# A change to a kernel

A Trainium2 kernel in Tile. Each change is traced through the code before it is run; then its result is given, and at the end why.

## The inputs

From the reference program:

~~~python
kernel_name = 'mk_gps_d1_gnn_r32_6e814c'
~~~

The reference program's inputs, by name, type and shape:

~~~text
x: float32 [3125, 256]
src: int32 [50000]
dst: int32 [50000]
L0_gnn_W: float32 [8, 256, 256]
L0_gnn_att_src: float32 [8, 256]
L0_gnn_att_dst: float32 [8, 256]
L0_gnn_bias_gat: float32 [8, 256]
L0_gnn_gate_weights: float32 [8]
L0_gnn_ln_gamma: float32 [256]
L0_gnn_ln_beta: float32 [256]
L0_gnn_Wo: float32 [256, 256]
L0_gnn_bo: float32 [256]
L0_mix_w_norm1: float32 [256]
L0_mix_w_qkv: float32 [256, 768]
L0_mix_w_out: float32 [256, 256]
L0_mix_b_out: float32 [256]
L0_mix_w_norm2: float32 [256]
L0_ffn_gate_w: float32 [256, 16]
L0_ffn_gate_b: float32 [16]
L0_ffn_w1: float32 [16, 256, 512]
L0_ffn_b1: float32 [16, 512]
L0_ffn_w2: float32 [16, 512, 256]
L0_ffn_b2: float32 [16, 256]
L0_ffn_gamma: float32 [256]
L0_ffn_beta: float32 [256]
~~~

## The kernel

This version passes the check below. Parts that the changes do not touch are left out, as marked.

~~~python
import math
from contextlib import ExitStack
import numpy as np
import concourse.bass as bass
import concourse.tile as tile
from concourse import mybir
from concourse._compat import with_exitstack
F32 = mybir.dt.float32
F16 = mybir.dt.float16
BF16 = mybir.dt.bfloat16
I32 = mybir.dt.int32
U16 = mybir.dt.uint16
AF = mybir.ActivationFunctionType
ALU = mybir.AluOpType
AX = mybir.AxisListType
PSUM = bass.MemoryType.PSUM
DRAM = bass.MemoryType.DRAM
N = 3125
D = 256
H = 8
E = 50000
P = 128
NT = 25
NPAD = NT * P
ROW = 528
F8 = mybir.dt.float8e4
ER, EC = 125, 400
SPAD = 32
SLEN = 51328
NX = 16
FF = 512
CAPX = NT * P
NI = 64
TMID = 1562
FROW = D + 3
BIGF = 1e30
WS = 64.0
GC = 8
LASTW = 6
CUTS = ((16, 8, 4), (256, 4, 7), (N, 2, 16))
def _windows(sig=4.0):
    wins, a = [], 0
    for end, c, _ in CUTS:
        while a < end:
            b = a + 1
            while b < end:
                m = E * (math.sqrt((b + 1) / N) - math.sqrt(a / N))
                if m + sig * math.sqrt(m) + (b + 1 - a) > P * c:
                    break
                b += 1
            wins.append((a, b - a, c))
            a = b
    return wins
def _groups(wins, most, least=0):
    out = []
    if least:
        wins, out = wins[:-least], [wins[-least:]]
    k = -(-len(wins) // most)
    cut = [len(wins) * i // k for i in range(k + 1)]
    return [wins[i:j] for i, j in zip(cut, cut[1:])] + out
class Plan:
    def __init__(self):
        wins = _windows()
        hg = []
        for _, c, most in CUTS[:-1]:
            hg += _groups([w for w in wins if w[2] == c], most)
        tw = [w for w in wins if w[2] == 2]
        k = -(-(len(tw) - LASTW) // CUTS[-1][2])
        size = [(len(tw) - LASTW) * (i + 1) // k - (len(tw) - LASTW) * i // k for i in range(k)] + [LASTW]
        self.groups = list(hg)
        for i, n in enumerate(size):
            if i % 2:
                self.groups.append(tw[:n])
                tw = tw[n:]
            else:
                self.groups.append(tw[-n:][::-1])
                tw = tw[:-n]
        left = {t: min(P, N - t * P) for t in range(NT)}
        self.order, self.low = [], {}
        for gi, g in enumerate(self.groups):
            for (n0, nw, _) in g:
                for n in range(n0, n0 + nw):
                    self.low.setdefault(n // P, gi > len(hg) and (gi - len(hg)) % 2 == 1)
                    left[n // P] -= 1
                    if left[n // P] == 0:
                        self.order.append(n // P)
        nodes = np.zeros((P, NT, 4), np.float32)
        p = np.arange(P)
        for t in range(NT):
            n = t * P + p
            nodes[:, t, 0] = np.where(n < N, n, 1e6)
        nodes[:, :, 2] = 1e6
        rows = np.zeros((NT, 3, 2, P), np.float32)
        rows[:, 1] = 1.0
        rows[:, 2, 1] = np.where(np.arange(NPAD).reshape(NT, P) < N, 0.0, 1e5)
        for (n0, nw, c) in wins:
            for j in range(nw):
                t, q = divmod(n0 + j, P)
                rows[t, 2, 1, q] = j
                nodes[q, t, 2] = c * P
            t, q = divmod(n0, P)
            for tt, k in ((t, 1), (t + 1, 0)):
                if tt < NT:
                    rows[tt, 0, k, q] = 1.0
                    rows[tt, 1, k, q] = 0.0
        self.rows = rows
        self.nodes = nodes
        self.jb, self.jb_at, self.jw = [], {}, []
        self.lanes = [len(g) * H for g in self.groups]
        self.kts = []
        for gi, g in enumerate(self.groups):
            lo, hi = min(w[0] for w in g), max(w[0] + w[1] for w in g)
            kts = list(range(lo // P, (hi - 1) // P + 1))
            self.kts.append(kts)
            for kt in kts:
                m = np.zeros((P, P), np.float16)
                mw = np.zeros((P, 16), np.float16)
                for w, (n0, nw, c) in enumerate(g):
                    for j in range(nw):
                        t, q = divmod(n0 + j, P)
                        if t == kt:
                            m[q, w * H:(w + 1) * H] = j + 1
                            mw[q, w] = 1.0
                self.jb_at[gi, kt] = len(self.jb)
                self.jb.append(m)
                self.jw.append(mw)
        self.jb = np.ascontiguousarray(np.stack(self.jb, 1))
        self.jw = np.ascontiguousarray(np.stack(self.jw, 1))
        self.batches = []
        cur, tiles = [], 0
        for gi, g in enumerate(self.groups):
            n = sum(w[2] for w in g)
            if tiles + n > P or gi in (1, len(hg)):
                self.batches.append(cur)
                cur, tiles = [], 0
            cur.append((gi, tiles))
            tiles += n
        self.batches.append(cur)
        nb = len(self.batches)
        self.tcol = np.zeros((P, nb, 2), np.float32)
        self.selt, self.selt_at = [], []
        for b, gs in enumerate(self.batches):
            kts = {}
            for gi, base in gs:
                i = base
                for (n0, nw, c) in self.groups[gi]:
                    kt = n0 // P
                    for cc in range(c):
                        m = kts.setdefault(kt, np.zeros((P, P), np.float16))
                        m[n0 - kt * P, i] = 1.0
                        self.tcol[i, b, 0] = P * cc
                        self.tcol[i, b, 1] = n0 - 1
                        i += 1
            self.selt_at.append([(kt, len(self.selt) + k) for k, kt in enumerate(sorted(kts))])
            self.selt += [kts[kt] for kt in sorted(kts)]
        self.selt = np.ascontiguousarray(np.stack(self.selt, 1))
        r = np.arange(P)
        self.bm = np.zeros((P, P + 4), np.float32)
        self.bm[:, :P] = r[:, None] // 32 == r[None, :] // 32
        self.bm[:, P:] = r[:, None] // 32 == np.arange(4)[None, :]
        self.tri = np.ascontiguousarray(np.concatenate(
            [r[:, None] < r[None, :], np.ones((P, P))], 1).astype(np.float16))
PLAN = Plan()
CONSTS = {
    "c_nodes": PLAN.nodes,
    "c_rows": PLAN.rows,
    "c_jb": PLAN.jb,
    "c_jw": PLAN.jw,
    "c_tcol": PLAN.tcol,
    "c_selt": PLAN.selt,
    "c_bm": PLAN.bm,
    "c_tri": PLAN.tri,
}
def bc(ap, n=P):
    return bass.AP(tensor=ap.tensor, offset=ap.offset, ap=[[0, n]] + [list(d) for d in ap.ap])
class Kern:
    def __init__(self, ctx, tc, A, out, dbg=None):
        self.ctx, self.tc, self.nc, self.A, self.out = ctx, tc, tc.nc, A, out
        self.uid = 0
    def pool(self, name, bufs=1, space=None, ctx=None, side=None):
        kw = {} if space is None else {"space": space}
        if side is not None:
            kw["side"] = side
        if space is not DRAM:
            kw["reuse_waits"] = "tile"
        return (ctx or self.ctx).enter_context(self.tc.tile_pool(name=name, bufs=bufs, **kw))
    def t(self, pool, shape, dt, tag, bufs=None):
        self.uid += 1
        kw = {} if bufs is None else {"bufs": bufs}
        return pool.tile(list(shape), dt, tag=tag, name=f"{tag}_{self.uid}", **kw)
    def iotaf(self, pool, shape, pattern, base, mult, tag):
        r = self.t(pool, shape, F32, tag)
        self.nc.gpsimd.iota(r, pattern=pattern, base=base, channel_multiplier=mult,
                            allow_small_or_imprecise_dtypes=True)
        return r
    def rsqrt(self, pool, out, v):
        nc = self.nc
        shp = list(v.shape)
        yi = self.t(pool, shp, I32, "rs_i")
        nc.vector.tensor_scalar(yi, v.bitcast(I32), 1, None, ALU.logical_shift_right)
        y = self.t(pool, shp, F32, "rs_y")
        nc.vector.tensor_scalar(y.bitcast(I32), yi, -1.0, float(0x5F3759DF), ALU.mult, ALU.add)
        t = self.t(pool, shp, F32, "rs_t")
        for i in range(3):
            nc.vector.tensor_mul(t, y, y)
            nc.vector.scalar_tensor_tensor(t, t, -0.5, v, ALU.mult, ALU.mult)
            nc.vector.scalar_tensor_tensor(out if i == 2 else y, t, 1.5, y, ALU.add, ALU.mult)
    def split(self, hi, lo, src):
        nc = self.nc
        nc.scalar.activation(hi, src, AF.Copy)
        nc.vector.tensor_tensor(lo, src, hi, ALU.subtract)
    def three(self, ps, lh, rh, first=True, last=True):
        n = len(lh)
        k = 0
        for (l, r) in zip(lh, rh):
            for (i, j) in ((0, 0), (0, 1), (1, 0)):
                self.nc.tensor.matmul(ps, lhsT=l[i], rhs=r[j], start=(first and k == 0),
                                      stop=(last and k == 3 * n - 1))
                k += 1
    def rows3(self, name, parts, scale):
        nc, sp = self.nc, self.sp
        n = sum(p[1] for p in parts)
        r = self.t(sp, [1, n], F32, "row_" + name)
        at = 0
        for ap, k, mem in parts:
            if mem:
                nc.sync.dma_start(r[:, at:at + k], ap[None, :])
            else:
                nc.vector.tensor_copy(r[:, at:at + k], ap)
            at += k
        if scale != 1.0:
            nc.vector.tensor_scalar(r, r, scale, None, ALU.mult)
        out = self.t(self.cp, [3, n], F16, "rows_" + name)
        for k in range(3):
            h = self.t(sp, [1, n], F16, f"row_{name}{k}")
            nc.vector.tensor_copy(h, r)
            if k < 2:
                nc.vector.tensor_tensor(r, r, h, ALU.subtract)
            nc.sync.dma_start(out[k:k + 1], h)
        return out
    def addrow(self, ps, m, row, start, stop, scaled=False):
        one = self.one64 if scaled else self.one3
        self.nc.tensor.matmul(ps, lhsT=one[:, :m], rhs=row, start=start, stop=stop)
    def consts(self):
        nc = self.nc
        cp = self.cp = self.pool("const")
        jp = self.t(cp, [P, P], I32, "jp")
        nc.gpsimd.iota(jp, pattern=[[1, P]], base=0, channel_multiplier=-1)
        self.id16 = self.t(cp, [P, P], F16, "id16")
        nc.vector.tensor_scalar(self.id16, jp, 0.0, None, ALU.is_equal)
        self.id32 = self.t(cp, [P, P], F32, "id32")
        nc.vector.tensor_scalar(self.id32, jp, 0.0, None, ALU.is_equal)
        self.iota = self.t(cp, [P, 1024], F16, "iota")
        nc.gpsimd.iota(self.iota, pattern=[[1, 1024]], base=0, channel_multiplier=0,
                       allow_small_or_imprecise_dtypes=True)
        self.ones32 = self.t(cp, [P, P], F32, "ones32")
        nc.vector.memset(self.ones32, 1.0)
        self.one3 = self.t(cp, [3, P], F16, "one3")
        nc.vector.memset(self.one3, 1.0)
        self.one64 = self.t(cp, [3, P], F16, "one64")
        nc.vector.memset(self.one64, WS)
        self.pcol = self.iotaf(cp, [P, 3], [[0, 3]], 0, 1, "pcol")
        nc.vector.tensor_scalar(self.pcol[:, 1:2], self.pcol[:, 0:1], float(NPAD), None, ALU.add)
        nc.vector.tensor_scalar(self.pcol[:, 2:3], self.pcol[:, 1:2], -1.0, None, ALU.mult)
        self.nodes = self.t(cp, [P, NT, 4], F32, "nodes")
        nc.sync.dma_start(self.nodes, self.A["c_nodes"])
        self.tcol = self.t(cp, list(PLAN.tcol.shape), F32, "tcol")
        nc.sync.dma_start(self.tcol, self.A["c_tcol"])
        self.jw = self.t(cp, list(PLAN.jw.shape), F16, "jw")
        nc.sync.dma_start(self.jw, self.A["c_jw"])
    def gate(self):
        nc, A = self.nc, self.A
        sp = self.sp
        g = self.t(sp, [P, H], F32, "gw")
        nc.sync.dma_start(g, bc(A["L0_gnn_gate_weights"]))
        m = self.t(sp, [P, 1], F32, "gm")
        nc.vector.tensor_reduce(m, g, AX.X, ALU.max)
        nc.vector.tensor_scalar(g, g, m, None, ALU.subtract)
        s = self.t(sp, [P, 1], F32, "gs")
        nc.scalar.activation(g, g, AF.Exp)
        nc.vector.tensor_reduce(s, g, AX.X, ALU.add)
        nc.vector.reciprocal(s, s)
        self.gw = self.t(self.cp, [P, H], F32, "gwn")
# ... lines 284 to 300 left out
    def weights(self):
# ... lines 302 to 311 left out
        U = self.t(self.psZ, [P, 2, H, 2], F32, "psZ")
# ... lines 313 to 391 left out
    def tables(self):
        dp = self.dp
        self.tab = self.t(dp, [N, ROW], F16, "tab")
        self.xn32 = self.t(dp, [NPAD, D], F32, "xn32")
        self.xTd = self.t(dp, [NT, P, 4 * P], F16, "xTd")
        self.srcp = self.t(dp, [1, SLEN], I32, "srcp")
        self.qT = self.t(dp, [NT, P, D], F32, "qT")
        self.xf = self.t(dp, [N, FROW], F32, "xf")
        self.xb = self.t(dp, [NPAD + P, D], F32, "xb")
        self.we = [self.t(dp, [NX, P, 8 * D], F16, f"we{k}") for k in range(2)]
    def table(self):
# ... lines 403 to 406 left out
        CH = 5
        x = self.t(sp, [P, NT, D], F32, "xall")
        rest = N - (NT - 1) * P
        nc.gpsimd.memset(x[:, NT - 1], 0.0)
        for c0 in range(0, NT, CH):
            n = min(CH, NT - 1 - c0)
            (nc.sync if c0 % 2 else nc.scalar).dma_start(
                x[:, c0:c0 + n], A["x"][c0 * P:(c0 + n) * P].rearrange("(c p) d -> p c d", p=P))
        nc.sync.dma_start(x[:rest, NT - 1], A["x"][(NT - 1) * P:N])
        st = self.t(sp, [P, NT, 6], F32, "st")
        mv = self.t(sp, [P, NT, 2], F32, "mv")
# ... lines 418 to 427 left out
        for c0 in range(0, NT, CH):
            xn = x[:, c0:c0 + CH]
            for i in range(CH):
                t = c0 + i
                if i % 2:
                    nc.scalar.activation(xn[:, i], xn[:, i], AF.Identity, scale=rs[:, 0, t:t + 1], bias=nb[:, t:t + 1])
                else:
                    nc.vector.tensor_scalar(xn[:, i], xn[:, i], rs[:, 0, t:t + 1], nb[:, t:t + 1], ALU.mult, ALU.add)
            tr = self.t(self.xp, [P, CH, ROW], F16, "trow")
# ... lines 437 to 458 left out
            if full < CH:
                nc.sync.dma_start(self.tab[r0 + full * P:r1], tr[:rest, full])
            nc.sync.dma_start(self.xTd[c0:c0 + CH].rearrange("c p f -> p c f"), xT.rearrange("p c a b -> p c (a b)"))
        nc.scalar.dma_start(self.xn32.rearrange("(c p) d -> p c d", p=P), x)
# ... lines 463 to 468 left out
    def mix1(self, t):
# ... lines 470 to 498 left out
        for a in range(2):
            nc.tensor.matmul(self.kv[:, a], lhsT=qk[:m, 1, a * P:(a + 1) * P], rhs=v[:m, a],
                             start=(t == 0 and a == 0), stop=(t == NT - 1 and a == 1))
        ps = self.t(self.psA, [P, 2 * D], F32, "psA")
        for a in range(2):
# ... lines 504 to 513 left out
    def edge_rows(self):
        nc, A, sp = self.nc, self.A, self.sp
        dv = A["dst"].rearrange("(p q) -> p q", q=EC)
        dd = self.t(sp, [ER, EC + 1], I32, "dd")
        nc.sync.dma_start(dd[:, :EC], dv)
        nc.gpsimd.iota(dd[:, EC:], pattern=[[0, 1]], base=0, channel_multiplier=EC)
        dn = self.t(sp, [ER, 1], I32, "dn")
        nc.vector.memset(dn, 1000000)
        nc.sync.dma_start(dn[:ER - 1], dv[1:, 0:1])
        self.dd, self.dn = dd, dn
        self.wrow = self.t(sp, [NT, 3, 2, P], F32, "wrow")
        nc.scalar.dma_start(self.wrow, A["c_rows"])
    def edges(self):
# ... lines 527 to 553 left out
        for t in range(NT):
# ... lines 555 to 561 left out
            if t % 5 in (1, 3):
# ... lines 563 to 565 left out
                nc.vector.tensor_scalar(sgn, sgn, float(EC), 0.5, ALU.add, ALU.mult)
            else:
                nc.vector.tensor_scalar(junk, pr[:, :EC], nval[:, t:t + 1], 0.0, ALU.is_lt, ALU.add,
                                        accum_out=c2[:, t:t + 1])
# ... lines 570 to 599 left out
    def source(self):
        nc, A, sp = self.nc, self.A, self.sp
        z = self.t(sp, [8, 332], I32, "zpad")
        nc.vector.memset(z, 0)
        nc.sync.dma_start(self.srcp[:, SPAD:SPAD + E], A["src"][None, :])
        nc.sync.dma_start(self.srcp[:, 0:SPAD], z[0:1, :SPAD])
        n = SLEN - SPAD - E
        nc.sync.dma_start(self.srcp[:, SPAD + E:SLEN].rearrange("a (p q) -> (a p) q", p=8), z[:, :n // 8])
    def misfits(self):
        nc, sp = self.nc, self.sp
        bad = self.t(sp, [P, NT], F32, "bad")
        nc.vector.tensor_tensor(bad, self.mend, self.nodes[:, :, 2], ALU.is_gt)
        self.badc = self.t(self.cp, [P, 3], F32, "badc")
        nc.vector.memset(self.badc, 0.0)
        nc.vector.tensor_reduce(self.badc[:, 0:1], bad, AX.X, ALU.add)
        uo = self.t(sp, [ER, EC], F16, "unord")
        nc.vector.tensor_tensor(uo[:, :EC - 1], self.dd[:, :EC - 1], self.dd[:, 1:EC], ALU.is_gt)
        nc.vector.tensor_reduce(self.badc[:ER, 1:2], uo[:, :EC - 1], AX.X, ALU.add)
        nc.vector.tensor_tensor(self.badc[:ER, 2:3], self.dd[:, EC - 1:EC], self.dn, ALU.is_gt)
    def scan_rows(self, gi):
        nc = self.nc
        g = PLAN.groups[gi]
        L = PLAN.lanes[gi]
        cap = g[0][2] * P
        mp = self.mp
        kts = PLAN.kts[gi]
        nk = len(kts)
        k0 = PLAN.jb_at[gi, kts[0]]
        head = cap > 256
        hp, nb = (self.mh, 5) if head else (mp, 8)
        jb = self.t(hp, [P, nk, P], F16, "jb", bufs=2)
        nc.sync.dma_start(jb, self.A["c_jb"][:, k0:k0 + nk])
        oh = self.t(hp, [P, nk, cap], F8, "ohr", bufs=nb)
        for i, kt in enumerate(kts):
            a = self.t(hp, [P, cap], F16, "oha", bufs=1)
            nc.vector.tensor_scalar(a, self.iota[:, :cap], self.mst[:, kt:kt + 1], None, ALU.is_ge)
# ... lines 636 to 648 left out
    def merge_batch(self, b):
# ... lines 650 to 655 left out
        for gi, base in gs:
            self.rows[gi] = self.scan_rows(gi)
            js = self.rows[gi][2]
            g = PLAN.groups[gi]
            C = g[0][2]
            W = len(g)
# ... lines 662 to 666 left out
        lst = PLAN.selt_at[b]
        selt = self.t(mp, [P, len(lst), P], F16, "selt", bufs=1)
        nc.sync.dma_start(selt, self.A["c_selt"][:, lst[0][1]:lst[-1][1] + 1])
        ps = self.t(self.psA, [P, 2 * D], F32, "psA")
        for i, (kt, k) in enumerate(lst):
            nc.tensor.matmul(ps[:, :2], lhsT=selt[:, i], rhs=self.ohl[:, kt], start=(i == 0), stop=(i == len(lst) - 1))
        b2 = self.t(mp, [P, 2], F32, "bt2", bufs=1)
        nc.vector.tensor_copy(b2, ps[:, :2])
# ... lines 675 to 707 left out
        for gi, base in gs:
            self.tiles[gi] = (si, dl, base)
    def gather(self, gi):
        nc = self.nc
        g = PLAN.groups[gi]
        C, W = g[0][2], len(g)
        S = C * W
        si, dl, base = self.tiles[gi]
        asc = self.t(self.gp, [P, C, 2, W, H], F16, "asc", bufs=2)
        xg = []
        for s in range(S):
            if s % GC == 0:
                xg.append(self.t(self.gp, [P, GC, ROW], F16, "xg"))
            ins = nc.gpsimd.indirect_dma_start(
                out=xg[-1][:, s % GC], out_offset=None, in_=self.tab,
# ... lines 723 to 728 left out
    def terms(self, out, src):
        self.nc.scalar.activation(out, src, AF.Copy)
    def group(self, gi, xg, asc):
        nc = self.nc
        sc = self.scp
        g = PLAN.groups[gi]
        C, W = g[0][2], len(g)
        S = C * W
        L = PLAN.lanes[gi]
        cap = C * P
        kts = PLAN.kts[gi]
        nk = len(kts)
        k0, oh, js = self.rows.pop(gi)
        si, dl, base = self.tiles[gi]
        nmax = max(w[1] for w in g)
        adb = self.t(sc, [P, nk, 2, L], F16, "adb")
        for i, kt in enumerate(kts):
            nc.vector.tensor_tensor(
                adb[:, i].rearrange("p k (w h) -> p k w h", h=H),
# ... lines 748 to 751 left out
        for q in range(0, cap, 512):
            n = min(512, cap)
            ps = self.t(self.psS, [P, 512], F32, "psS")
            for i in range(nk):
                for k in range(2):
                    nc.tensor.matmul(ps[:L, :n], lhsT=adb[:, i, k], rhs=oh[:, i, q:q + n],
                                     start=(i == 0 and k == 0), stop=False)
            for c in range(q // P, (q + n) // P):
                for k in range(2):
                    nc.tensor.matmul(ps[:L, P * c - q:P * (c + 1) - q],
                                     lhsT=asc[:, c, k].rearrange("p w h -> p (w h)"), rhs=self.id16,
                                     start=False, stop=(k == 1 and c == (q + n) // P - 1))
            nc.scalar.activation(fb[:L, q:q + n], ps[:L, :n], AF.Copy, scale=0.2)
            nc.vector.tensor_tensor(eb[:L, q:q + n], ps[:L, :n], fb[:L, q:q + n], ALU.max)
# ... lines 766 to 779 left out
        al = self.t(sc, [P, C, L, 2], F16, "al")
        for c0 in range(0, C, 4):
            cn = min(4, C - c0)
            pvs = []
            for src in ((eb,) if C == 2 else (fb, eb)):
                ps = self.t(self.psS, [P, 512], F32, "psS")
                for c in range(cn):
                    nc.tensor.transpose(ps[:, c * L:(c + 1) * L], src[:L, P * (c0 + c):P * (c0 + c + 1)],
                                        self.id32[:L, :L])
                pvs.append(ps[:, :cn * L].rearrange("p (c l) -> p c l", c=cn))
            pv = pvs[-1]
            if C > 2:
# ... lines 792 to 798 left out
        nq = self.t(sc, [P, S, nmax], F16, "nq")
        nc.vector.tensor_tensor(nq, self.iota[:, None, 1:1 + nmax].to_broadcast([P, S, nmax]),
                                dl[:, base:base + S].unsqueeze(2).to_broadcast([P, S, nmax]), ALU.is_equal)
        nm = self.t(sc, [P, S, nmax], I32, "nm")
        nc.scalar.activation(nm, nq, AF.Copy, scale=-1.0)
        for w, (n0, nw, _) in enumerate(g):
            z = self.t(self.psZ, [P, 2, 256], F32, "psZ")
            nn = nw * H
            for c0 in range(0, C, 2):
# ... lines 808 to 813 left out
                for c in range(c0, c0 + 2):
                    s = w * C + c
                    x = xg[s // GC][:, s % GC]
                    for a in range(2):
                        for (xh, ph) in ((0, 0), (0, 1), (1, 0)):
                            nc.tensor.matmul(z[:, a, :nn], lhsT=x[:, xh * D + a * P:xh * D + (a + 1) * P],
                                             rhs=p16[:, c - c0, :, ph],
                                             start=(c == 0 and a == 0 and xh == 0 and ph == 0),
                                             stop=(c == C - 1 and a == 1 and xh == 1))
            lo = n0
            while lo < n0 + nw:
                t = lo // P
                hi = min(n0 + nw, (t + 1) * P)
                if t not in self.zt:
                    self.zt[t] = self.t(self.zp, [P, 2, H, P], F32, "ztl" if PLAN.low[t] else "zt",
                                        bufs=1 if PLAN.low[t] else 2)
                    self.zn[t] = 0
                    if t == NT - 1:
                        nc.vector.memset(self.zt[t][:, :, :, N - t * P:], 0.0)
                zt = self.zt[t]
                zv = z[:, :, (lo - n0) * H:(hi - n0) * H].rearrange("p a (n h) -> p a n h", h=H)
                nc.scalar.activation(zt[:, :, :, lo - t * P:hi - t * P].rearrange("p a h n -> p a n h"), zv, AF.Copy)
                self.zn[t] += hi - lo
                if self.zn[t] == min(P, N - t * P) and self.tp is not None:
                    self.project(t)
                lo = hi
            if self.merging is not None:
                for _ in range(-(-14 // W) if w < W - 1 else 99):
                    if next(self.merging, 0) == 0:
                        self.merging = None
                        break
            self.beside(-(-self.stages // (W - w)))
    def project(self, t):
        nc = self.nc
        zt = self.zt.pop(t)
        ps = self.t(self.psP, [P, D], F32, "psP")
        for a in range(2):
            for h in range(H):
                nc.tensor.matmul(ps, lhsT=zt[:, a, h], rhs=self.wg[:, a, h], start=(a == 0 and h == 0), stop=False)
        self.addrow(ps, P, self.grow, False, True)
        self.aggregated(t, ps, 1.0 / WS)
    def pairs(self, order):
        self.todo = [order[i:i + 2] for i in range(0, len(order), 2)]
        self.half, self.order = [], []
        self.ahead = []
        for _ in range(2):
            self.next_pair()
    def next_pair(self):
        if self.todo:
            ts = self.todo.pop(0)
            xx = self.t(self.rq, [P, 2, D], F32, "q_xn", bufs=3)
            for i, t in enumerate(ts):
                self.nc.sync.dma_start(xx[:, i], self.xn32[t * P:(t + 1) * P])
            cell = []
            self.ahead.append((ts, xx, cell))
            self.later.append((self.attend(ts, xx, cell), 5))
    def aggregated(self, t, agg, scale):
        nc = self.nc
        ts, xx, cell = self.ahead[0]
        if not self.half:
            self.rr = self.t(self.rq, [P, 2, D], F32, "q_r", bufs=2)
        i = len(self.half)
        assert ts[i] == t
        nc.vector.scalar_tensor_tensor(self.rr[:, i], agg, scale, xx[:, i], ALU.mult, ALU.add)
        self.half.append(t)
        if len(self.half) == len(ts):
            self.ahead.pop(0)
            self.later.append((self.token(ts, self.rr, cell), 9))
            self.half = []
            self.next_pair()
    def beside(self, n=None):
        while (n is None or n > 0) and (self.later or self.active):
            while self.later and len(self.active) < 2:
                self.active.append(self.later.pop(0)[0])
            piece = self.active.pop(0)
            self.stages -= 1
            try:
                next(piece)
                self.active.append(piece)
            except StopIteration:
                pass
            if n is not None:
                n -= 1
        if not self.later and not self.active:
            self.stages = 0
    def stats(self, pool, x, k, tag):
        nc = self.nc
        st = self.t(pool, [P, 2, 6], F32, tag + "st")
        mv = self.t(pool, [P, 2, 2], F32, tag + "mv")
        for i in range(k):
            nc.vector.bn_stats(st[:, i], x[:, i])
            nc.vector.bn_aggr(mv[:, i], st[:, i])
        return mv
    def normal(self, pool, out, x, mv, rs, k, tag):
        nc = self.nc
        nb = self.t(pool, [P, 2], F32, tag + "nb")
        nc.vector.scalar_tensor_tensor(nb[:, :k], mv[:, :k, 0], -1.0, rs[:, :k], ALU.mult, ALU.mult)
        for i in range(k):
            nc.scalar.activation(out[:, i], x[:, i], AF.Identity, scale=rs[:, i:i + 1], bias=nb[:, i:i + 1])
    def attend(self, ts, xx, cell):
        nc, tp = self.nc, self.tp
        k = len(ts)
        x = self.t(tp, [P, 2, D], F32, "kX", bufs=2)
        qT = self.t(tp, [P, 2, D], F32, "kA", bufs=2)
        for i, t in enumerate(ts):
            m = min(P, N - t * P)
            if m < P:
# ... lines 921 to 927 left out
        for i in range(k):
# ... lines 929 to 932 left out
            nc.vector.tensor_scalar(z[:, i], ps[:, :, P:P + 4], 1e-6, None, ALU.add)
            pss.append(ps)
        nc.vector.reciprocal(z[:, :k], z[:, :k])
        for i in range(k):
# ... lines 937 to 960 left out
        nc.vector.tensor_tensor(h[:, :k], h[:, :k], x[:, :k], ALU.add)
        cell.append(h)
    def token(self, ts, r, cell):
        nc, tp = self.nc, self.tp
        k = len(ts)
        ms = [min(P, N - t * P) for t in ts]
        mv = self.stats(tp, r, k, "k_a")
# ... lines 968 to 981 left out
        nc.vector.tensor_tensor(h[:, :k], h[:, :k], ps[:, :k], ALU.add)
        for i, t in enumerate(ts):
            nc.sync.dma_start(self.out[t * P:t * P + ms[i]], h[:ms[i], i])
        yield
# ... lines 986 to 1027 left out
        nc.vector.scalar_tensor_tensor(gx[:, :k, 1], w0, 1.0 / (WS * WS), gx[:, :k, 2], ALU.mult, ALU.subtract)
        for i, t in enumerate(ts):
            nc.sync.dma_start(self.xf[t * P:t * P + ms[i]], fx[:ms[i], i])
        at = len(self.order)
        self.order += ts
        o2 = self.one[:, at:at + 2]
# ... lines 1034 to 1063 left out
        nc.vector.tensor_tensor(f[:, :k], f[:, :k], pb[:, :k], ALU.add)
        for i, t in enumerate(ts):
            nc.sync.dma_start(self.xb[t * P:(t + 1) * P], f[:, i])
    def turn32(self, src, k):
        nc = self.nc
        ps = self.t(self.psA, [P, 2, D], F32, "psA")
        for i in range(k):
            for a in range(2):
                nc.tensor.transpose(ps[:, i, a * P:(a + 1) * P], src[:, i, a * P:(a + 1) * P], self.id32)
        out = self.t(self.tp, [P, 2, 2, P], F32, "kC", bufs=3)
        nc.scalar.activation(out[:, :k].rearrange("p i a b -> p i (a b)"), ps[:, :k], AF.Copy)
        return out
    def ffn_plan(self):
        nc, fp = self.nc, self.fp
        ip, row0, neg0 = (self.pcol[:, k:k + 1] for k in range(3))
        i16 = self.iota[:, :NX]
        no = len(self.order)
        CK = 5
        it = self.t(fp, [P, no, 2], F32, "f_it")
        lws = []
        for x in range(0, no, CK):
# ... lines 1085 to 1092 left out
            nc.vector.tensor_tensor(lw, self.iota[:, None, None, :P].to_broadcast([P, CK, 2, P]),
                                    rf.unsqueeze(3).to_broadcast([P, CK, 2, P]), ALU.is_equal)
            lws.append(lw)
        ci = self.t(fp, [P, NX], I32, "f_ci")
        nc.vector.tensor_scalar(ci, self.carry, float(P - 1), None, ALU.add)
# ... lines 1098 to 1155 left out
    def split_expert(self, e):
        nc, A, wp = self.nc, self.A, self.ep
        for k, (name, a) in enumerate((("L0_ffn_w1", 2), ("L0_ffn_w2", 4))):
            src = A[name][e].rearrange("(a p) f -> p a f", p=P)
            out = self.we[k][e].rearrange("p (k a f) -> p k a f", k=2, a=a)
# ... lines 1161 to 1168 left out
    def item_in(self, i):
        nc, ip = self.nc, self.ip
        ws = [self.t(ip, [P, 2, 4 * D], F16, f"i_w{k}", bufs=3) for k in range(2)]
        b1 = self.t(ip, [P, 4], F32, "i_b1", bufs=3)
        with self.tc.issue_after(self.wget[i - 3].ins if i > 2 else self.planned.ins):
            e = nc.vector.value_load(self.ei[0:1, i:i + 1], min_val=0, max_val=min(i, NX - 1))
            for w, res in zip(ws, self.wres):
                got = nc.vector.tensor_copy(w.rearrange("p k f -> p (k f)"),
                                            res[:, :min(i + 1, NX)][:, bass.ds(e, 1)].rearrange("p a f -> p (a f)"))
            self.wget.append(got)
            nc.vector.tensor_copy(b1, self.b1[:, bass.ds(e, 1)].rearrange("p a f -> p (a f)"))
        xg = self.t(ip, [P, FROW], F32, "i_xs", bufs=5)
        xs = xg[:, :D].bitcast(F16)
        self.xget.append(nc.gpsimd.indirect_dma_start(
            out=xg, out_offset=None, in_=self.xf,
            in_offset=bass.IndirectOffsetOnAxis(ap=self.toki[:, i:i + 1], axis=0)))
# ... lines 1185 to 1200 left out
    def item_out(self, i, w, hh, gx):
        nc, ip = self.nc, self.ip
        py = self.t(self.psY, [P, D], F32, "psY")
        self.three(py, [(hh[:, 0, b], hh[:, 1, b]) for b in range(4)],
                   [tuple(w[:, j, b * D:(b + 1) * D] for j in range(2)) for b in range(4)])
        g = self.t(ip, [P, 1], F32, "i_g", bufs=3)
        nc.vector.tensor_scalar(g, gx[:, 0:1], self.ef[:, i:i + 1], gx[:, 1:2], ALU.is_equal, ALU.mult)
        nc.vector.tensor_tensor(g, g, gx[:, 2:3], ALU.add)
        ys = self.t(ip, [P, D], F32, "i_ys", bufs=3)
        nc.vector.tensor_scalar(ys, py, g, None, ALU.mult)
        nc.gpsimd.indirect_dma_start(out=self.xb, out_offset=bass.IndirectOffsetOnAxis(
            ap=self.rowi[:, i:i + 1], axis=0), in_=ys, in_offset=None, compute_op=ALU.add)
# ... lines 1213 to 1235 left out
    def add_out(self, t, n, v):
        last = t + n == NT
        f = n - last
        if f:
            self.nc.gpsimd.dma_start(out=self.out[t * P:(t + f) * P].rearrange("(c p) d -> p c d", p=P), in_=v[:, :f],
                                     accum_op=ALU.add)
        if last:
            self.nc.gpsimd.dma_start(out=self.out[(NT - 1) * P:N], in_=v[:N - (NT - 1) * P, f], accum_op=ALU.add)
    def ffn(self):
        nc = self.nc
        with ExitStack() as s:
# ... lines 1247 to 1261 left out
            for i in range(NI + 1):
                cur = self.item_in(i) if i < NI else None
                if i:
                    self.item_out(i - 1, *last)
                if i % 5 == 0 and 20 < i <= 20 + NT:
                    with self.tc.issue_after(self.xget[i - 1].ins):
                        self.add_out(i - 25, 5, self.fbet[:, None, :].to_broadcast([P, 5, D]))
# ... lines 1269 to 1277 left out
    def gnn(self):
        batch_of = {gi: b for b, gs in enumerate(PLAN.batches) for gi, _ in gs}
        ng = len(PLAN.groups)
        nh = sum(g[0][2] > 2 for g in PLAN.groups)
        ahead = 1
        self.rows, self.tiles, self.zt, self.zn = {}, {}, {}, {}
        self.later, self.active, self.stages, self.v, self.tp = [], [], 0, {}, None
        self.merging = None
        with ExitStack() as s:
# ... lines 1287 to 1321 left out
            for gi in range(ng + ahead):
                if gi < ng:
                    while merged < batch_of[max(gi, 1)]:
                        merged += 1
                        with self.tc.high_priority(1000) if merged == 0 else ExitStack():
                            for _ in self.merge_batch(merged):
                                pass
# ... lines 1329 to 1331 left out
                if gi <= nh:
                    n = NT - len(mix)
                    self.later += mix[:-(-NT * (gi + 1) // (nh + 1)) - n]
                    del mix[:-(-NT * (gi + 1) // (nh + 1)) - n]
                    self.stages = 3 * len(self.later) + len(self.active)
                    if gi == 0:
                        self.beside()
                if gi > nh:
                    for _ in range(1 if gi < nh + 7 else 2):
                        if split < NX:
                            self.split_expert(split)
# ... lines 1343 to 1346 left out
                if gi >= ahead:
                    self.group(gi - ahead, *got.pop(gi - ahead))
                    if gi - ahead == nh - 1:
                        self.beside()
# ... lines 1351 to 1361 left out
                if gi > nh:
                    self.stages = sum(n for _, n in self.later) + 8 * len(self.active)
                if gi == ng:
                    self.beside()
    def flag(self):
        nc = self.nc
        with ExitStack() as s:
            pf = self.pool("psF", space=PSUM, ctx=s)
            ps = self.t(pf, [P, 3], F32, "psF")
            nc.tensor.matmul(ps, lhsT=self.ones32, rhs=self.badc, start=True, stop=True)
            f = self.t(self.cp, [P, 1], F32, "flagf")
            nc.vector.tensor_reduce(f, ps, AX.X, ALU.add)
            fi = self.t(self.cp, [P, 1], I32, "flagi")
            nc.vector.tensor_scalar(fi, f, 1.0, None, ALU.min)
        return nc.values_load(fi[0:1, 0:1], min_val=0, max_val=1)
    def general(self):
        nc, tc, A = self.nc, self.tc, self.A
        HALF, CK = NPAD // 2, 400
        agg = self.t(self.dp, [NPAD, D], F32, "agg")
        with ExitStack() as s:
# ... lines 1382 to 1399 left out
            W = self.t(g1, [P, 2, H, D], F32, "g_w")
# ... lines 1401 to 1425 left out
            with tc.For_i(0, NT, 1) as d:
# ... lines 1427 to 1451 left out
                for h in range(H):
# ... lines 1453 to 1475 left out
                    for a in range(2):
# ... lines 1477 to 1479 left out
                        nc.scalar.activation(zT, ps[:, :P], AF.Copy)
                        nc.tensor.matmul(po[:, :D], lhsT=zT, rhs=W[:, a, h], start=(h == 0 and a == 0),
                                         stop=(h == H - 1 and a == 1))
                o = self.t(g2, [P, D], F32, "g_o")
                nc.vector.tensor_copy(o, po[:, :D])
# ... lines 1485 to 1501 left out
    def run(self):
        self.consts()
        self.dp = self.pool("dram", space=DRAM)
        self.wp = self.pool("wts")
        self.gnn()
        self.ffn()
        rv = self.flag()
        with self.tc.If(rv > 0):
            self.general()
_INS = ["x", "src", "dst", "L0_gnn_W", "L0_gnn_att_src", "L0_gnn_att_dst", "L0_gnn_bias_gat",
# ... lines 1512 to 1516 left out
def body(ctx, tc, A, out):
    Kern(ctx, tc, A, out).run()
def kernel(**inputs):
# ... lines 1520 to 1527 left out
    for name, a in arrays.items():
        A[name] = nc.dram_tensor(name, a.shape, mybir.dt.from_np(a.dtype), kind="ExternalInput").ap()
    out = nc.dram_tensor("out", (N, D), F32, kind="ExternalOutput").ap()
# ... lines 1531 to 1535 left out
~~~

## The check

Each version is built for the chip and then run in the instruction-level simulator with its race detector on. The run must end, and the outputs must be finite and agree with the reference within bounds. A version can fail by a data race, a semaphore race, a deadlock, NaN or inf, wrong values, a read of memory that it has not written, or a refusal by the build. The simulator fills memory that was never written with NaN and refuses most reads of bytes that still belong to an earlier tile. Tile gives a tile its slot at its first write; tiles of one tag take their slots in the order in which the code first writes them, while other ready work may be reordered; a deadlock over slots is found when the kernel is built.

## Change 1, to the kernel above

~~~diff
--- before.py
+++ after.py
@@ -37,6 +37,7 @@
 WS = 64.0
 GC = 8
 LASTW = 6
+LASTG = 3
 CUTS = ((16, 8, 4), (256, 4, 7), (N, 2, 16))
 def _windows(sig=4.0):
     wins, a = [], 0
@@ -67,20 +68,28 @@
         tw = [w for w in wins if w[2] == 2]
         k = -(-(len(tw) - LASTW) // CUTS[-1][2])
         size = [(len(tw) - LASTW) * (i + 1) // k - (len(tw) - LASTW) * i // k for i in range(k)] + [LASTW]
+        tail = []
+        for n in size[-1 - LASTG:]:
+            tail.append(n)
+        rest = tw[sum(tail):]
+        tw = tw[:sum(tail)]
         self.groups = list(hg)
-        for i, n in enumerate(size):
+        for i, n in enumerate(size[:-1 - LASTG]):
             if i % 2:
-                self.groups.append(tw[:n])
-                tw = tw[n:]
+                self.groups.append(rest[:n])
+                rest = rest[n:]
             else:
-                self.groups.append(tw[-n:][::-1])
-                tw = tw[:-n]
+                self.groups.append(rest[-n:][::-1])
+                rest = rest[:-n]
+        for n in tail:
+            self.groups.append(tw[-n:][::-1])
+            tw = tw[:-n]
         left = {t: min(P, N - t * P) for t in range(NT)}
         self.order, self.low = [], {}
         for gi, g in enumerate(self.groups):
             for (n0, nw, _) in g:
                 for n in range(n0, n0 + nw):
-                    self.low.setdefault(n // P, gi > len(hg) and (gi - len(hg)) % 2 == 1)
+                    self.low.setdefault(n // P, gi > len(hg) and gi < len(self.groups) - LASTG and (gi - len(hg)) % 2 == 1)
                     left[n // P] -= 1
                     if left[n // P] == 0:
                         self.order.append(n // P)
~~~

### Trace

1. The diff, hunk by hunk.
 - Hunk 1 adds `LASTG = 3`.
 - Hunk 2 builds `tail` from the last four sizes, cuts `tw` into a low part (`tw`) and an upper part (`rest`), alternates ends over `rest` only, then appends the tail groups in descending order.
 - The same hunk changes `self.low`, which chooses tag `ztl` (one slot) or `zt` (two slots) in `group`.
 - The tables derived from `self.groups` follow, among them `order`, `kts`, `jb`, `batches`, `selt`. No instruction call in the code is added or removed.

2. The real windows. `E/sqrt(N)` is 894.43, so a window from node a of nw nodes has m = 894.43(sqrt(a+nw) - sqrt(a)), and it fits when m + 4 sqrt(m) + nw <= 256.
 - nw = 7 fits from a = 259, 8 from 342, 9 from 437, 10 from 545, 11 from 666, 12 from 801, 13 from 949.
 - From 256: one window of 6 to 262; twelve of 7 to 346; twelve of 8 to 442; twelve of 9 to 550; twelve of 10 to 670. That is 49 windows.
 - Twelve of 11 then reach 802 (61 windows), thirteen of 12 reach 958 (74), and so on to about 199 windows at 3125.

3. Sizes. With 199 windows, k = ceil(193/16) = 13. The cuts 193*i//13 are 0, 14, 29, 44, 59, 74, 89, 103, 118, 133, 148, 163, 178, 193. So `size` has 14 entries and ends 15, 15, 15, 6.
 - `size[-1 - LASTG:]` is `[15, 15, 15, 6]`, so `sum(tail)` is 51.
 - `size[:-1 - LASTG]` is the first ten. The ten sizes sum to 148, and 199 - 51 = 148, so `rest` is used up exactly. Every window lands in exactly one group; no coverage fault.

4. Where the cut falls. Window 49 starts at 670, window 50 at 681, window 51 at 692. So `rest` begins at node 692. Tile 5 is nodes 640 to 767, so the cut is inside tile 5: nodes 640..691 go to the tail and 692..767 go to `rest`.

5. Group order, as offsets past `len(hg)`. Offset 0 takes the top of `rest`, reversed. Offset 1 is `rest[:n]` with n = 15: windows 51..65, starting at 692, 703, 714, 725, 736, 747, 758, 769, 780, 791, 802, 814, 826, 838, 850, ending at 862. Offsets 2 to 9 keep alternating. Offset 10, the first tail group, is `tw[-15:][::-1]`: windows 50 down to 36, nodes 691 down to about 541.

6. Values of `low`. `gi < len(self.groups) - LASTG` allows offsets below 11. Tile 5 is first named at offset 1: odd and below 11, so `low[5]` is True. Tile 6 (768..895) is also first named at offset 1, so `low[6]` is True. Tiles 4, 3, 2 are first named in the tail, at offset 10 or later: offset 10 is even and 11, 13 are excluded, so they are False.

7. Slots of the accumulated tiles. `self.zt[t] = self.t(self.zp, [P, 2, H, P], F32, "ztl" if PLAN.low[t] else "zt", bufs=1 if PLAN.low[t] else 2)`. At offset 1, window 0 (692..702): t = 5 is new, and its first write takes the only `ztl` slot. `self.zn[5]` becomes 11.
 - Windows 1 to 5 bring `zn[5]` to 66 at node 758.
 - Window 6 (758..768) straddles: hi = 768, `zn[5]` becomes 76. The test `self.zn[t] == min(P, N - t * P)` wants 128, so `project(5)` is not called and `self.zt.pop(5)` does not happen.
 - Next, t = 6: a new `ztl` tile, whose first write is the activation for node 768. Its slot is still tile 5's.

8. Question: can tile 5 be released without tile 6? Its remaining 52 nodes, 640..691, come from offset 10: windows 50, 49 and those below, down to the one that holds 640. Only then does `zn[5]` reach 128 and `project(5)` read the tile. The release of tile 5 depends on those later writes and on the projecting matmuls. Since other ready work may be reordered, it remains to see whether offset 10 can run ahead of tile 6's first write.

9. The z tiles settle that. Each window uses `z = self.t(self.psZ, [P, 2, 256], F32, "psZ")`, 2 KiB per partition, that is one PSUM bank; the Trainium skill gives PSUM eight banks per partition. A z slot returns only when the copies `nc.scalar.activation(zt[:, :, :, ...], zv, AF.Copy)` have read it.
 - At offset 1, window 6's copy of node 768 needs tile 6's slot. Windows 7 to 14 are also entirely in tile 6.
 - That is nine z tiles that cannot be drained before tile 6 has a slot. At most eight banks exist, and `psA`, `psS` and `psP` tiles need some too.
 - z tiles of one tag are first written in code order, so the z tiles of offset 10 come after these nine. The ninth z already has no slot, so offset 10's z tiles never start. The pool's exact count is in left-out lines, but no count up to eight changes this.

10. The cycle: tile 6's first write waits for tile 5's release; tile 5's release waits for offset 10's copies; those wait for z slots held by copies into tile 6. The `ztl` tag order adds a second edge for tile 7 and beyond. No schedule escapes.

11. Was this absent before the change? There, offset 1 began at node 256 = 2*128, exactly a tile edge, since `CUTS` ends a window run at 256. Ascending from there, each `ztl` tile is completed and projected before the next is opened, so one slot is enough. The new start at 692 breaks that property for tile 5.

12. The other places.
 - Descending tail: a straddling window opens the lower tile before it finishes the upper one, needing two live tiles; `zt` has two slots, and tile 5 is `ztl`. This closes.
 - `PLAN.order` is recomputed from the same group order, and a straddling window completes its tiles in ascending order in both places, so `assert ts[i] == t` holds as far as the printed lines show.
 - `kts` is built as a contiguous range from each group's lowest and highest node, and each group's windows are adjacent. Tail groups span few tiles (541..691 touches 4 and 5), so `jb`, `ohr` and `adb` do not exceed the largest earlier groups. `batches` still limits a batch to 128 of what the code counts as `tiles`.
 - The left-out parts of `gnn` decide when `self.tp` is set; a later `tp` only delays `project`, and so cannot free tile 5 earlier.

13. Weighing: one certain fault stands, the slot cycle on `ztl` between tiles 5 and 6, found when the kernel is scheduled at build. Numeric results are never reached. The forecast is a deadlock. The remaining doubt is the hand arithmetic of the cut, but a cut on a tile edge would need node 640 or 768, far from 692.

Verdict before the run: it deadlocks (chance of passing: 3 in 100).

### Result

The version deadlocked.

~~~text
DeadlockException: Deadlock detected!
Tile nq_1134_6653 (needed by I-6654, InstTensorTensor from kernel.py::809) is waiting for a slot of tag 'nq' of pool 'score' (bufs=1); all of that tag's slots are held by nq_1072_6182.
Tile nm_1073_6184 (needed by I-6185, InstActivation from kernel.py::812) is waiting for a slot of tag 'nm' of pool 'score' (bufs=1); all of that tag's slots are held by nm_819_5048.
Tile jb_1420_8208 (needed by I-8209, InstDMACopy from kernel.py::640) is waiting for a slot of tag 'jb' of pool 'merge' (bufs=2); all of that tag's slots are held by jb_1392_8088, jb_1411_8166.
Tile q_xn_1153_6757 (needed by I-6758, InstDMACopy from kernel.py::875) is waiting for a slot of tag 'q_xn' of pool 'queue' (bufs=3); all of that tag's slots are held by q_xn_1093_6341, q_xn_738_4450, q_xn_786_4806.
Tile selt_1932_11001 (needed by I-11002, InstDMACopy from kernel.py::678) is waiting for a slot of tag 'selt' of pool 'merge' (bufs=1); all of that tag's slots are held by selt_1446_8328.
Tile ztl_943_5533 (needed by I-5534, InstActivation from kernel.py::844) is waiting for a slot of tag 'ztl' of pool 'zt' (bufs=1); all of that tag's slots are held by ztl_822_5065.
Tile psZ_976_5676 (needed by I-5679, InstMatmult from kernel.py::828) is waiting for a slot of tag 'psZ' of pool 'psZ' (bufs=2); all of that tag's slots are held by psZ_941_5517, psZ_957_5601.
Tile pm_1004_5788 (needed by I-5789, InstTensorTensor from kernel.py::818) is waiting for a slot of tag 'pm' of pool 'pm' (bufs=2); all of that tag's slots are held by pm_977_5677, pm_987_5723.
Tile xg_1053_6046 (needed by I-6049, InstDMACopy from kernel.py::730) is waiting for a slot of tag 'xg' of pool 'xg' (bufs=7); all of that tag's slots are held by xg_1052_6020, xg_742_4506, xg_743_4532, xg_798_4890, xg_799_4916, xg_800_4942, xg_801_4968.
[cut]
~~~

## Trying a fix

Steps 7 to 10 found this: `ztl_943` is tile 6, `ztl_822` the unfinished tile 5, and `psZ_941`, `psZ_957` hold both z slots. The message is cut. A repair must start `rest` on a tile edge; node 640, window 46, qualifies without another accumulator slot.

~~~diff
--- before.py
+++ after.py
@@ -72,4 +72,8 @@
         for n in size[-1 - LASTG:]:
             tail.append(n)
+        edge = max(i for i in range(sum(tail) + 1) if tw[i][0] % P == 0)
+        for j in range(sum(tail) - edge):
+            size[2 * j + 1] += 1
+            tail[j % LASTG] -= 1
         rest = tw[sum(tail):]
         tw = tw[:sum(tail)]
~~~

The tail becomes 13, 13, 14 and 6 windows; five ascending groups grow to 16, so `rest` starts at node 640 and holds 153 windows. Each `ztl` tile then completes before the next opens. Groups stay within 16 windows and batches within 128. One `selt` tile grows to about ten blocks, 256 bytes more than nine, which could overrun tight SBUF; a hidden slot cycle is the other doubt. Chance of passing: 77 in 100.

The patched version passed the check.

The pass confirms that starting `rest` on a tile edge removes the deadlock, and that the larger groups and the `selt` tile built; the patched version was not run on a chip. The patch cures the order and adds no wait or slot. The word "must" in the try was too strict: a second `ztl` slot, if SBUF had room for it, would also let tile 6 open while tile 5 waits; that was not tried. It gives up part of the change's grouping: the tail shrinks from 51 windows to 46, and five ascending groups take 16 windows instead of 15. The space estimate for `selt` was not tested alone.

## Why change 1 failed

The deciding rule comes from the check's statement: a slot is given at first write, and tiles of one tag are written in code order. So with a one-slot tag, the work that fills and projects one tile must be able to run before the first write of the next. Here it could not: the copies into tile 5 at offset 10 needed z slots, and both were held by z tiles whose copies waited for tile 6. Before the change the ascending run began at node 256, a tile edge, and that start, with the ascending order, protected the one-slot `ztl` line.

On a chip. The build stops while the instructions are being ordered, so no program exists and nothing reaches a chip.

The trace in hindsight. The forecast was right. Steps 4 to 7 decided it, and step 9 closed the way out. Recounting gives 199 windows, sizes 14, 15, 15, 15, 15, 15, 14, 15, 15, 15, 15, 15, 15, 6, and the node starts as written. Step 9 rested on a left-out `psZ` count and argued from an upper bound of eight; the message settles it as two, so the third z tile already waits. Step 12 left open when `self.tp` is set; that does not touch the cycle. The trace forecast no second fault, and the patched version showed none.

To carry over. When a change reorders work that fills accumulation tiles, check where each run starts against the tile edges: with a one-slot tag, the work that fills and reads each tile must be able to finish before the next tile of that tag is first written. A tag with more slots allows as many unfinished tiles as it has slots. Where the code writes the filling work later, check whether it can run ahead or needs slots that the waiting work holds.
